# A change to a kernel

A Trainium2 kernel in raw Bass. Each change is traced through the code before it is run; then its result is given, and at the end why.

## The inputs

From the reference program:

~~~python
kernel_name = 'mk_adaln_d1_jaxref_r8_ed8d82'
~~~

The reference program's inputs, by name, type and shape:

~~~text
L0_attn_x: float32 [1, 1024, 256]
L0_attn_Wq: float32 [256, 256]
L0_attn_bq: float32 [256]
L0_attn_Wk: float32 [256, 256]
L0_attn_bk: float32 [256]
L0_attn_Wv: float32 [256, 256]
L0_attn_bv: float32 [256]
L0_attn_Wo: float32 [256, 256]
L0_attn_bo: float32 [256]
L0_attn_slopes: float32 [16]
L0_ffn_router_w: float32 [16, 256]
L0_ffn_expert_bias: float32 [16]
L0_ffn_gate_proj: float32 [16, 256, 224]
L0_ffn_up_proj: float32 [16, 256, 224]
L0_ffn_down_proj: float32 [16, 224, 256]
L0_c: float32 [1, 256]
L0_wmod: float32 [256, 1536]
~~~

## The kernel

This version passes the check below. Parts that the changes do not touch are left out, as marked.

~~~python
from contextlib import ExitStack
import numpy as np
import concourse.bass as bass
from concourse import mybir
F32 = mybir.dt.float32
BF16 = mybir.dt.bfloat16
U32 = mybir.dt.uint32
I32 = mybir.dt.int32
ALU = mybir.AluOpType
ACT = mybir.ActivationFunctionType
AX_X = mybir.AxisListType.X
P = 128
T = 1024
NT = T // P
E = 256
KE = E // P
H = 16
D = E // H
G = 4
QG = T // G
H_LOOP = 14
N_SUM = H_LOOP * NT
CH = 512
NCH = T // CH
TC = CH // P
NU = NCH * NT
LN_EPS = 1e-5
GATE_MIN = 0.25
HT = P // D
Q_PARTS = (0, 1, 0, 1, 2, 0)
K_PARTS = (0, 0, 1, 1, 0, 2)
R_MX = 4 * D
R_QK = 6 * D
# ... lines 34 to 38 left out
SLOTS = 2
# ... lines 40 to 43 left out
NX = 16
TOPK = 4
INTER = 224
IH = INTER // 2
WARM_LOAD = 14
WARM_GATHER = 10
NTAB = 48
OWN_DVE = (0, 2, 4, 6)
# ... lines 52 to 57 stand in the diff
    i = np.arange(P)[:, None]
    dist = -np.abs(i - (np.arange(W_DIST)[None, :] - DIST0)).astype(np.float32)
    c = (np.arange(P) % NT)[:, None]
    j = np.arange(T)[None, :]
    same = (j // P) == c
    alibi_key = np.where(same, 0, -np.abs(j - P * c)).astype(np.float32)
    alibi_sign = np.sign(np.arange(NT)[None, :] - c).astype(np.float32)
    pick = np.zeros((P, G * (D + 1)), np.float32)
    for g in range(G):
        for d in range(D + 1):
            pick[32 * g + d, (D + 1) * g + d] = 1.0
    t = np.arange(T)
    rows = [((t // P) % TC == k) * 1.0 for k in range(TC)]
    qrows = np.stack(rows * 3 + [r * (t % P) for r in rows] * 3)
    return {
        "ident": np.eye(P, dtype=np.float32),
        "dist": dist,
        "alibi_key": alibi_key,
        "alibi_sign": alibi_sign,
# ... lines 77 to 85 stand in the diff
def on_partitions(ap, n):
    return bass.AP(ap.tensor, ap.offset, [[0, n]] + [list(a) for a in ap.ap])
def adaln_block(nc, a, out):
    with ExitStack() as ctx:
        def sb(name, shape, dt=F32):
            return ctx.enter_context(nc.sbuf_tensor(name, shape, dt))
        def sem(name):
            return ctx.enter_context(nc.semaphore(name))
        def dram(name, shape, dt):
            return nc.dram_tensor(name, shape, dt, kind="Internal").ap()
        q_rows = dram("q_rows", [H, 6 * D, T], BF16)
        k_rows = dram("k_rows", [H, 6 * D, T], BF16)
        al_rows = dram("al_rows", [6, H * NT, T], BF16)
        os_rows = dram("os_rows", [H_LOOP, 2 * D, T], F32)
        inv_rows = dram("inv_rows", [H_LOOP, T], F32)
        xn_rows = dram("xn_rows", [T, E], F32)
        z_rows = dram("z_rows", [TOPK * T, E], F32)
        w_gu = sb("w_gu", [P, NX, KE, 2 * INTER])
        w_dn = sb("w_dn", [P, NX, 2, E])
        flat_gu = w_gu[:].rearrange("p x k n -> p (x k n)")
        flat_dn = w_dn[:].rearrange("p x k n -> p (x k n)")
        def carver(flat):
            used = [0]
            def carve(shape, dt=F32):
                n = int(np.prod(shape[1:])) * (1 if dt in (F32, U32, I32) else 2) // (1 if dt in (F32, U32, I32) else 4)
# ... lines 111 to 131 left out
        rw_raw = early([NX, E])
        x_sb = sb("x_sb", [P, NT, E])
        hT = sb("hT", [P, KE, T])
        wo_sb = sb("wo_sb", [P, KE, E])
        cond = sb("cond", [P, KE])
        cond_silu = sb("cond_silu", [P, KE])
        cond_bc = sb("cond_bc", [P, KE, P])
        modc = sb("modc", [P, 4, KE])
        gates = sb("gates", [P, 2, E])
        qk_bias = sb("qk_bias", [P, 2, KE])
        q_bias_s = sb("q_bias_s", [P, KE])
        v_bias = sb("v_bias", [P, E])
        o_bias = sb("o_bias", [P, E])
        x_bias = sb("x_bias", [P, NX])
        rwT = sb("rwT", [P, KE, NX])
        slopes = sb("slopes", [P, H])
# ... lines 148 to 154 stand in the diff
        mv = sb("mv", [P, NT, 2])
        std = sb("std", [P, NT])
        rstd = sb("rstd", [P, NT])
        al_sign = sb("al_sign", [P, NT])
        sign_part = sb("sign_part", [P, 3, NT], BF16)
        v_all = sb("v_all", [P, NT, E])
        q_st = sb("q_st", [P, SLOTS, T], BF16)
        k_st = sb("k_st", [P, NCH, SLOTS, T], BF16)
# ... lines 163 to 172 left out
        o_sb = sb("o_sb", [P, 2, QG])
        rsum = sb("rsum", [P, 2, G])
        attn_l = sb("attn_l", [P, 2, G, 2 * D])
        sum_c = sb("sum_c", [N_SUM, P])
        attT = sb("attT", [P, KE, T])
        inv = hT
        al_rest = attT[:, 0, :]
        xn = v_all
# ... lines 181 to 193 stand in the diff
        over = late([P, NX, NT])
        n_tiles = late([P, NX])
        ends = late([P, NX])
        starts = late([P, NX])
        pos = late([P, NT, TOPK])
# ... lines 199 to 209 stand in the diff
        exp_i = late([1, NTAB], I32)
        late = carver(probs[:].rearrange("p s n -> p (s n)"))
        xg = late([P, 4, E])
        xT = late([P, 2, KE, P])
        silu = late([P, 2, INTER])
        hid = late([P, 2, INTER])
        hidT = late([P, 2, 2, P])
# ... lines 217 to 224 stand in the diff
        z_sb += [v_all[:, TC * n:TC * n + TC, :].rearrange("p t e -> p (t e)") for n in range(2)]
        z_sb = [z.rearrange("p (j e) -> p j e", j=TOPK) for z in z_sb]
        ps = ctx.enter_context(nc.psum_tensor("ps", [P, 8, CH], F32))
        pick = route[:, 0:G * (D + 1)]
        ps_max = [ps[:, 2 * b:2 * b + 2, :] for b in range(2)]
        ps_st = [ps[:, 4 + b, :] for b in range(3)]
        ps_o = ps[:, 7, 0:QG]
        ps_m = ps[0:NT, 7, QG:QG + P]
        ps_ot = ps[:, 0, 0:2 * G * (D + 1)].rearrange("p (b g d) -> p b g d", b=2, g=G)
        ps_turn = [ps[P - 2 * D:P, 4 + n, :] for n in range(2)]
# ... lines 235 to 254 left out
        act_evac = sem("act_evac")
# ... lines 256 to 289 left out
        pv_done = sem("pv_done")
# ... lines 291 to 309 left out
        y1_ready = sem("y1_ready")
        x2_done = sem("x2_done")
        var2_done = sem("var2_done")
        stats_done = sem("stats_done")
        std2_done = sem("std2_done")
        rstd2_done = sem("rstd2_done")
        xn_done = [sem("xn_done0"), sem("xn_done1")]
        xn_stored = sem("xn_stored")
# ... lines 318 to 329 stand in the diff
        tab_parts = sem("tab_parts")
        tab_done = sem("tab_done")
        gathered = [sem(f"gathered{s}") for s in range(4)]
        xgT_ready = sem("xgT_ready")
        xT_act = sem("xT_act")
        xT_dve = sem("xT_dve")
        gu_ready = sem("gu_ready")
        silu2_done = sem("silu2_done")
        hid_done = sem("hid_done")
        hidT_ready = sem("hidT_ready")
        hidT_evac = sem("hidT_evac")
# ... lines 341 to 349 left out
        WQ, WK, MODA, XT, Q0, K0, WV, WO, MODB, GATE, V0, Q1, K1 = 0, 1, 2, 3, 7, 9, 11, 12, 13, 14, 15, 19, 21
        N_GROUPS = 23
        emptied_by = (["dve"] * 3 + ["act", "dve"] * 2 + ["act"] * 16)
        bank_of = [0, 1, 2, 3, 4, 5, 6, 7, 2, 3, 4, 5, 6, 2, 3, 4, 5, 6, 7, 4, 5, 6, 4]
        def count(group, engine):
            return sum(e == engine for e in emptied_by[:group + 1])
        def wait_emptied(eng, group):
            s = dve_evac if emptied_by[group] == "dve" else act_evac
# ... lines 358 to 362 left out
        def steps(step):
            for c in range(-2, H):
                step(c)
        def maxima(c, p):
            g, q = (c + 1, 6) if p == 0 else (c + 2, 2 * p - 2)
            return (g, q) if 0 <= g < H else None
        def own_unit(j):
            return NCH * j + j // TC
# ... lines 371 to 378 left out
        def store_term(eng, w, f, first, last, g):
            rows, part = ((q_rows, Q_PARTS[g]), (k_rows, K_PARTS[g]))[w]
            return eng.dma_start(rows[first:last, D * g:D * g + D, :],
                                 qk_part[D * first - P * f:D * last - P * f, w, f, part, :])
        @block.sync
        def _(sp):
# ... lines 385 to 388 left out
            sp.dma_start(ident[:], a["ident"]).then_inc(ident_in, 16)
# ... lines 390 to 400 left out
            sp.dma_start(q_st[R_QK:R_QK + R_AL], a["query_rows"].bitcast(BF16).unsqueeze(1).broadcast_to([R_AL, SLOTS, T])).then_inc(rows_in, 16)
            sp.dma_start(k_st[R_QK + R_AL:R_ALL].rearrange("p c s n -> p (c s) n"),
                         a["one_rows"].bitcast(BF16).unsqueeze(1).broadcast_to([R_M, NCH * SLOTS, T])).then_inc(rows_in, 16)
            def store_head(h, w):
                rows, p0 = (q_rows, k_rows)[w], D * h
                for k in range(2):
                    src = (qk_part[p0:p0 + D, 0, 0, 0:2, :] if w == 0 else
                           qk_part[p0:p0 + D, 1, 0, k:k + 1, :].broadcast_to([D, 2, T]))
                    sp.dma_start(rows[h, 2 * D * k:2 * D * k + 2 * D, :].rearrange("(g r) t -> r g t", g=2),
# ... lines 410 to 419 left out
            def load_st(h):
                s = h % SLOTS
                sp.dma_start(q_st[0:R_QK, s, :], q_rows[h]).then_inc(st_in[s], 16)
                for ch in range(NCH):
                    sp.dma_start(k_st[0:R_QK, ch, s, :], k_rows[h]).then_inc(st_in[s], 16)
            def load_al(h):
                s = h % SLOTS
                for ch in range(NCH):
                    sp.dma_start(k_st[R_QK:R_QK + R_AL, ch, s, :],
# ... lines 429 to 447 left out
            def store_o(h):
                sp.wait_ge(o_evac, h + 1)
                sp.dma_start(os_rows[h].rearrange("r (g n) -> g r n", g=G), o_sb[:, h % 2, :]).then_inc(o_stored[h % 2], 16)
            def place_rows(g):
                sp.wait_ge(m_done, g + 1)
                for r in range(R_M):
                    to = R_QK + R_AL + r
                    sp.dma_start(q_st[to:to + 1, g % SLOTS, :].rearrange("p (i x) -> p i x", i=NT),
                                 m_row[:, r, :]).then_inc(m_in, 16)
            def step(c):
                if c == H - 2:
                    store_o(c - 1)
                if 2 <= c + 1 < H:
# ... lines 461 to 469 left out
                if 0 <= c + 1 < H:
                    place_rows(c + 1)
                if 2 <= c + 3 < H:
                    if c == -1:
                        sp.wait_ge(qk_terms, 16 * 8)
                    if c + 3 == HT:
                        sp.wait_ge(qk_stored[2], 16 * 12)
                    sp.wait_ge(max_used, NT * c + 2 * NT)
                    load_max(c + 3)
                if c == -1:
# ... lines 480 to 485 stand in the diff
                             xn[:, TC * hf:TC * hf + TC, :]).then_inc(xn_stored, 16)
            for s in range(4):
                sp.wait_ge(scattered[s], 16 * len(range(s, MAX_TILES, 4)))
            for t in range(NT):
                sp.dma_start(z_sb[t], z_rows.rearrange("(j t p) e -> p t j e", p=P, j=TOPK)[:, t]).then_inc(z_in[t], 16)
            for t in range(NT):
                if t in SUM_DVE:
                    sp.wait_ge(acc_done, SUM_DVE.index(t) + 1)
# ... lines 494 to 498 left out
        def _(act):
# ... lines 500 to 513 left out
            for ch in range(NCH):
                g = XT + KE * ch
                act.wait_ge(pe_group, g + 1)
                act.activation(hT[:, 0, CH * ch:CH * ch + CH], ps[:, bank_of[g], :], ACT.Identity,
                               bias=modc[:, 0, 0:1], scale=modc[:, 1, 0:1]).then_inc(act_evac, 1)
            def evac_qk(n, g, w, f, ch):
# ... lines 520 to 523 left out
                act.activation(qk_f[:, n % 2], ps[:, bank_of[g], :], ACT.Identity, bias=bias,
                               scale=D ** -0.5 if w == 0 else 1.0).then_inc(act_evac, 1)
                act.wait_ge(act_evac, count(g, "act"))
                act.copy(qk_part[:, w, f, 0, CH * ch:CH * ch + CH], qk_f[:, n % 2]).then_inc(qk_first, 1)
            def second_part(n, w, f, ch):
                act.wait_ge(qk_rest, n + 1)
                act.copy(qk_part[:, w, f, 1, CH * ch:CH * ch + CH], qk_r[:, n % 2]).then_inc(qk_second, 1)
# ... lines 531 to 537 left out
            act.wait_ge(consts_in, 16 * 4)
            act.wait_ge(q_bias_done, 1)
            for n in range(4):
                evac_qk(n, Q0 + n, n // 2, 0, n % 2)
            for w in range(2, 4):
                act.wait_ge(pe_group, WV + w - 1)
                act.copy(wT[:, w].rearrange("p k f -> p (k f)"), ps[:, bank_of[WV + w - 2], :]).then_inc(act_evac, 1)
            act.wait_ge(dist_in, 16)
            act.wait_ge(slopes_in, 16)
            make_bias_t(0)
            act.wait_ge(pe_group, MODB + 1)
            act.copy(modc[:, 2:4, :].rearrange("p m k -> p (m k)"), ps[:, bank_of[MODB], 0:2 * KE]).then_inc(raw_mod, 1)
            act.copy(rwT[:].rearrange("p k n -> p (k n)"), ps[:, bank_of[MODB], 32:32 + KE * NX]).then_inc(act_evac, 1)
            act.wait_ge(pe_group, GATE + 1)
            act.copy(gates[:].rearrange("p g e -> p (g e)"), ps[:, bank_of[GATE], :]).then_inc(act_evac, 1)
            for g in range(4):
                act.wait_ge(pe_group, V0 + g + 1)
                act.copy(v_all[:, 2 * g:2 * g + 2, :].rearrange("p t e -> p (t e)"), ps[:, bank_of[V0 + g], :]).then_inc(act_evac, 1)
                act.wait_ge(qk_second, 4)
                for w in range(2):
                    store_term(act, w, 0, 2, HT, g).then_inc(qk_terms, 16)
            make_bias_t(1)
            call_table(ACT.Exp)
            for n in range(4, 8):
# ... lines 562 to 564 left out
            def part_rows(g):
# ... lines 566 to 568 left out
                act.copy(m_f[:], ps_m).then_inc(m_copied, 1)
# ... lines 570 to 572 left out
            def step(c):
                for u in range(NU):
                    j, ch = u // NCH, u % NCH
                    if c >= 0:
# ... lines 577 to 580 left out
                        if ch == 0 and 4 * c + (j - 4) // 2 + 1 > 0:
                            act.wait_ge(pv_done, 4 * c + (j - 4) // 2 + 1)
# ... lines 583 to 586 left out
                    if u == 3 and 1 <= c + 1 < H:
# ... lines 588 to 590 left out
            def evac_o(h):
                act.wait_ge(pv_done, 4 * h + 4)
                if h >= 2:
                    act.wait_ge(o_stored[h % 2], 16 * (h // 2))
                act.copy(o_sb[:, h % 2, :], ps_o).then_inc(o_evac, 1)
            steps(step)
            evac_o(H - 1)
            def root(hf):
                act.wait_ge(var2_done, hf + 1)
                act.activation(std[:, TC * hf:TC * hf + TC], std[:, TC * hf:TC * hf + TC], ACT.Sqrt).then_inc(std2_done, 1)
            call_table(ACT.Sqrt)
            act.wait_ge(turned, 1)
            act.copy(attT[P - 2 * D:P, 1, 0:CH], ps_turn[0]).then_inc(att_act, 1)
            root(0)
            act.wait_ge(rstd2_done, 1)
            for t in range(TC):
                act.activation(xn[:, t, :], x_sb[:, t, :], ACT.Identity, bias=shift2[:, t:t + 1],
                               scale=rstd[:, t:t + 1]).then_inc(xn_done[0], 1)
            root(1)
            for g in range(4):
                hf, k = g // KE, g % KE
# ... lines 612 to 617 stand in the diff
            call_table(ACT.Silu)
            def tile(i, c):
                k = 4 * i + c if isinstance(i, int) else None
                if k is None or k + 1 < MAX_TILES:
                    act.wait_ge(xgT_ready, at(i, c + 1) + 1)
                    if k is None or k + 1 >= 2:
                        act.wait_ge(gu_ready, at(i, c + 1) - 1)
                    act.activation(xT[:, (c + 1) % 2, 0, :], ps[:, 0, 0:P], ACT.Identity,
                                   bias=modc[:, 2, 0:1], scale=modc[:, 3, 0:1]).then_inc(xT_act, 1)
                if k is None or 0 <= k - 1 < MAX_TILES:
# ... lines 628 to 630 left out
                    act.copy(hidT[0:IH, (c - 1) % 2], ps[0:IH, 4 + (c - 1) % 2, 0:2 * P].rearrange("p (a n) -> p a n", a=2)).then_inc(hidT_evac, 1)
# ... lines 632 to 638 left out
            for t in SUM_POOL:
                act.wait_ge(z_in[t], 16)
                for j in range(TOPK):
# ... lines 642 to 644 left out
        def _(pool):
            pool.dma_start(al_sign[:], a["alibi_sign"]).then_inc(sign_in, 16)
            pool.dma_start(slope_hc[:], bass.AP(a["slopes"].tensor, a["slopes"].offset, [[1, H], [0, NT], [1, 1]])).then_inc(sign_in, 16)
            pool.dma_start(slopes[:], on_partitions(a["slopes"], P)).then_inc(slopes_in, 16)
            for n, b in enumerate(("bq", "bk")):
                pool.dma_start(qk_bias[:, n, :], a[b].rearrange("(k p) -> p k", p=P), allow_slow_non_contiguous=True).then_inc(consts_in, 16)
            pool.dma_start(v_bias[:], on_partitions(a["bv"], P)).then_inc(consts_in, 16)
            pool.dma_start(o_bias[:], on_partitions(a["bo"], P)).then_inc(consts_in, 16)
            pool.dma_start(x_bias[:], on_partitions(a["expert_bias"], P)).then_inc(late_in, 16)
            pool.dma_start(triangle[:].rearrange("p a b -> p (a b)"), a["triangle"].bitcast(BF16)).then_inc(late_in, 16)
            pool.dma_start(route[:], a["route"]).then_inc(late_in, 16)
            pool.memset(v_st[:], 0.0).then_inc(v_init, 1)
            pool.wait_ge(v_init, 1)
            pool.memset(v_st[:, :, :, D:2 * D], 1.0).then_inc(v_init, 1)
# ... lines 659 to 666 left out
            def stage_v(h):
                if h >= 2:
                    pool.wait_ge(pv_done, 4 * h - 4)
                pool.tensor_copy(v_st[:, h % 2, :, 0:D], v_all[:, :, D * h:D * h + D]).then_inc(v_staged, 1)
            chain = [0]
            def link(ins):
                chain[0] += 1
                ins.then_inc(pool_chain, 1)
                pool.wait_ge(pool_chain, chain[0])
# ... lines 676 to 698 left out
            for g in range(4):
                pool.wait_ge(act_evac, count(V0 + g, "act"))
                last = pool.tensor_tensor(v_all[:, 2 * g:2 * g + 2, :], v_all[:, 2 * g:2 * g + 2, :],
                                          v_bias[:].unsqueeze(1).broadcast_to([P, 2, E]), ALU.add)
# ... lines 703 to 720 left out
            pool.tensor_scalar(modc[:, 3, :], modc[:, 3, :], 1.0, None, ALU.add).then_inc(raw_mod, 1)
            def gate_signs():
                pool.wait_ge(act_evac, count(GATE, "act"))
                link(pool.tensor_scalar(gsign[:], gates[:], 0.0, 2.0, ALU.is_ge, ALU.mult))
                link(pool.tensor_scalar(gsign[:], gsign[:], -1.0, None, ALU.add))
# ... lines 726 to 728 left out
            def gate_output():
                link(pool.tensor_tensor(gates[:], gabs[:], gsign[:], ALU.mult))
                pool.wait_ge(act_evac, count(WO, "act"))
                pool.tensor_tensor(wo_sb[:], wT[:, 3], gates[:, 0:1, :].broadcast_to([P, KE, E]), ALU.mult).then_inc(wo_done, 1)
            def add_o_bias():
                link(pool.tensor_tensor(o_bias[:], o_bias[:], gates[:, 0, :], ALU.mult))
                pool.wait_ge(xh_done, NT)
                pool.tensor_tensor(x_sb[:], x_sb[:], o_bias[:].unsqueeze(1).broadcast_to([P, NT, E]), ALU.add).then_inc(xg_done, 1)
# ... lines 737 to 742 left out
            def join_heads():
                for s in range(2):
                    pool.wait_ge(o_stored[s], 16 * H_LOOP // 2)
                half = P // D
                pool.dma_start(sum_c[:], os_rows[:, D, :].rearrange("h (a n) -> h a n", n=P)).then_inc(sums_in, 16)
                pool.dma_start(attT[:, 0, :], os_rows[0:half, 0:D, :]).then_inc(att_in, 16)
                pool.dma_start(attT[0:D * (H_LOOP - half), 1, :], os_rows[half:H_LOOP, 0:D, :]).then_inc(att_in, 16)
# ... lines 750 to 752 left out
                for k, (first, last) in enumerate(((0, half), (half, H_LOOP))):
                    pool.dma_start(inv[0:(last - first) * D, k, :],
                                   inv_rows[first:last].unsqueeze(1).broadcast_to([last - first, D, T])).then_inc(att_in, 16)
            def step(c):
                if 1 <= c and c + 1 < H:
                    stage_v(c + 1)
                if 0 <= c and c + 3 < H:
                    make_bias_d(c + 3)
                if 1 <= c + 1 < H:
                    split_rows(c + 1)
                if 0 <= c and c + 3 < H:
                    make_bias_p(c + 3)
                if 0 <= c < 3:
                    pool.wait_ge(qk_split, 8)
                    for w in range(2):
                        for g in (2 * c, 2 * c + 1):
                            store_term(pool, w, 1, HT, H, g).then_inc(qk_stored[2], 16)
# ... lines 770 to 786 left out
                if c == H - 2:
# ... lines 788 to 790 left out
            def first_expert(c):
                return max(0, min(c, H - 3) - C_EXP) + max(0, c - H + 3) * 3
            steps(step)
            load_expert(H - 1)
# ... lines 795 to 802 left out
            def scatter(n):
                pool.wait_ge(y_evac, n + 1)
                pool.indirect_dma_start(z_rows, bass.IndirectOffsetOnAxis(ap=tab_i[:, n, 1:2].bitcast(U32), axis=0),
                                        y_sb[:, n % 4, :], None, bounds_check=TOPK * T - 1,
# ... lines 807 to 816 left out
            for n, t in enumerate(SUM_POOL):
                for j in range(TOPK):
                    pool.wait_ge(z_scaled, TOPK * n + j + 1)
                    ins = pool.tensor_tensor(x_sb[:, t, :], x_sb[:, t, :], z_sb[t][:, j, :], ALU.add)
                    if j < TOPK - 1:
# ... lines 822 to 824 left out
        def _(dve):
# ... lines 826 to 828 left out
            def link(ins):
                chain[0] += 1
                ins.then_inc(dve_chain, 1)
                dve.wait_ge(dve_chain, chain[0])
# ... lines 833 to 840 left out
            dve.tensor_scalar(std[:], mv[:, :, 1], LN_EPS, None, ALU.add).then_inc(var_done, 1)
# ... lines 842 to 846 left out
            for w in range(2):
                dve.wait_ge(pe_group, WQ + w + 1)
                dve.tensor_copy(wT[:, w].rearrange("p k f -> p (k f)"), ps[:, bank_of[WQ + w], :]).then_inc(dve_evac, 1)
# ... lines 850 to 855 left out
            dve.tensor_copy(al_part[:, 3:6, :].rearrange("p g (j n) -> p g j n", n=P),
                            sign_part[:].unsqueeze(3).broadcast_to([P, 3, NT, P])).then_inc(sign_done, 1)
            dve.wait_ge(pe_group, MODA + 1)
            dve.tensor_copy(modc[:, 0:2, :].rearrange("p m k -> p (m k)"), ps[:, bank_of[MODA], 0:2 * KE]).then_inc(dve_evac, 1)
            dve.wait_ge(dve_evac, MODA + 1)
            dve.tensor_scalar(modc[:, 1, :], modc[:, 1, :], 1.0, None, ALU.add).then_inc(mod_done, 1)
            dve.wait_ge(mod_done, 1)
            for ch in range(NCH):
                g = XT + KE * ch + 1
                dve.wait_ge(pe_group, g + 1)
                dve.tensor_scalar(hT[:, 1, CH * ch:CH * ch + CH], ps[:, bank_of[g], :], modc[:, 1, 1:2], modc[:, 0, 1:2],
                                  ALU.mult, ALU.add).then_inc(dve_evac, 1)
            dve.tensor_copy(cond_bc[:], cond_silu[:].unsqueeze(2).broadcast_to([P, KE, P])).then_inc(bc_done, 1)
            dve.wait_ge(consts_in, 16 * 4)
            dve.tensor_scalar(q_bias_s[:], qk_bias[:, 0, :], D ** -0.5, None, ALU.mult).then_inc(q_bias_done, 1)
# ... lines 871 to 879 left out
            def step(c):
                for p in range(NT // 2):
# ... lines 882 to 888 left out
                    if c == H - 2 and p == 3:
                        invert_sums()
                    if c == H - 1 and p == 2:
                        normalise_last(H - 2)
                    if c == H - 1 and p == 3:
                        dve.wait_ge(att_in, 16 * 4)
                        normalise(slice(0, P), 0)
                        normalise(slice(0, P - 2 * D), 1)
            def row_max(g, q):
# ... lines 898 to 905 left out
                dve.tensor_tensor_reduce(
                    junk[:, n % 2, :], ps_max[n % 2].rearrange("p b n -> p (b n)"), bias_t[:, g % 2, off:off + T], 1.0, -3.0e38,
                    ALU.add, ALU.max, mx[:, g % 2, q:q + 1]).then_inc(max_used, 1)
            def own_tile(c, j):
# ... lines 910 to 914 left out
                dve.tensor_tensor(bank[:, t * P:t * P + P], bank[:, t * P:t * P + P], bias_d[:, c % D_SLOTS, :],
                                  ALU.add).then_inc(own_done, 1)
# ... lines 917 to 919 left out
            def normalise_last(h):
                dve.wait_ge(ot_ready, h - H_LOOP + 1)
                link(dve.reciprocal(rsum[:], ps_ot[:, :, :, D]))
                n = D * (h - H_LOOP)
                dve.tensor_tensor(attn_l[:, :, :, n:n + D], ps_ot[:, :, :, 0:D],
                                  rsum[:].unsqueeze(3).broadcast_to([P, 2, G, D]), ALU.mult).then_inc(att_last, 1)
# ... lines 926 to 928 left out
            normalise_last(H - 1)
            dve.wait_ge(turned, 2)
            dve.tensor_copy(attT[P - 2 * D:P, 1, CH:T], ps_turn[1]).then_inc(att_dve, 1)
            dve.wait_ge(xg_done, 1)
            def residual(t):
                dve.wait_ge(y1_ready, t + 1)
                dve.tensor_tensor(x_sb[:, t, :], ps[:, y1_banks[t % 4], 0:E], x_sb[:, t, :], ALU.add).then_inc(x2_done, 1)
                dve.wait_ge(x2_done, t + 1)
                dve.bn_stats(stats[:, t, :], x_sb[:, t, :]).then_inc(stats_done, 1)
            def variance(hf):
                dve.wait_ge(stats_done, TC * hf + TC)
                for n in range(TC * hf, TC * hf + TC):
                    last = dve.bn_aggr(mv[:, n, :], stats[:, n, :])
                link(last)
                dve.tensor_scalar(std[:, TC * hf:TC * hf + TC], mv[:, TC * hf:TC * hf + TC, 1], LN_EPS, None,
                                  ALU.add).then_inc(var2_done, 1)
# ... lines 945 to 954 left out
            residual(7)
            variance(1)
            dve.wait_ge(std2_done, 2)
            link(dve.reciprocal(rstd[:, TC:NT], std[:, TC:NT]))
            for t in range(TC, NT):
                dve.tensor_scalar(xn[:, t, :], x_sb[:, t, :], mv[:, t, 0:1], rstd[:, t:t + 1],
                                  ALU.subtract, ALU.mult).then_inc(xn_done[1], 1)
            col = [G * (D + 1)]
# ... lines 963 to 974 stand in the diff
                link(last)
                for t in range(TC * hf, TC * hf + TC):
                    last = dve.max_index(top8_i[:, t, :], top8[:, t, :], logits[:, t, :])
                link(last)
                r = slice(TC * hf, TC * hf + TC)
# ... lines 980 to 987 stand in the diff
            link(dve.tensor_reduce(top_s, top_e, AX_X, ALU.add))
            link(dve.reciprocal(top_s, top_s))
            dve.tensor_tensor(top_w, top_e, top_s.unsqueeze(2).broadcast_to([P, NT, TOPK]), ALU.mult).then_inc(w_top_done, 1)
            dve.wait_ge(before_ready, 1)
            counts = ps[:, 3, 0:NX]
            link(dve.tensor_tensor(over, counts.unsqueeze(2).broadcast_to([P, NX, NT]),
                                   c_sizes.unsqueeze(1).broadcast_to([P, NX, NT]), ALU.is_gt))
            link(dve.tensor_reduce(n_tiles, over, AX_X, ALU.add))
            dve.memset(starts, 1.0)
            link(dve.tensor_copy(before, ps[:, 2, 0:P].rearrange("p (t x) -> p t x", t=NT)))
# ... lines 998 to 1027 stand in the diff
            dve.wait_ge(tab_parts, 1)
            link(dve.scalar_tensor_tensor(out=tab_f, in0=ps[:, 4, NTAB:2 * NTAB], scalar=float(P), in1=tab_f,
# ... lines 1030 to 1035 stand in the diff
                    dve.wait_ge(xgT_ready, at(i, c + 1) + 1)
                    if k is None or k + 1 >= 2:
                        dve.wait_ge(gu_ready, at(i, c + 1) - 1)
                    dve.tensor_scalar(xT[:, (c + 1) % 2, 1, :], ps[:, 1, 0:P], modc[:, 3, 1:2], modc[:, 2, 1:2],
                                      ALU.mult, ALU.add).then_inc(xT_dve, 1)
                if k is None or 0 <= k < MAX_TILES:
                    dve.wait_ge(silu2_done, at(i, c) + 1)
                    if k is None or k >= 2:
                        dve.wait_ge(hidT_ready, at(i, c) - 1)
# ... lines 1045 to 1053 left out
            for t in SUM_DVE:
                dve.wait_ge(z_in[t], 16)
                for j in range(TOPK):
                    ins = dve.scalar_tensor_tensor(out=x_sb[:, t, :], in0=z_sb[t][:, j, :], scalar=top_w[:, t, j:j + 1],
                                                   in1=x_sb[:, t, :], op0=ALU.mult, op1=ALU.add)
                    if j < TOPK - 1:
# ... lines 1060 to 1062 left out
        def _(pe):
            def group(g):
                b = bank_of[g]
                if b in bank_of[:g]:
                    wait_emptied(pe, max(n for n in range(g) if bank_of[n] == b))
                return ps[:, b, :]
            def transpose_w(w, g):
                pe.wait_ge(w_in[w], 16)
                b = group(g)
                for k in range(KE):
                    for f in range(KE):
                        last = pe.transpose(b[:, k * E + f * P:k * E + f * P + P],
                                            w_raw[:, w, f, k * P:k * P + P], ident[:])
# ... lines 1076 to 1083 left out
            def project_t(g, w, f, ch, k):
                b = group(g) if k == 0 else ps[:, bank_of[g], :]
                ins = pe.matmul(b, wT[:, w, k, f * P:f * P + P], hT[:, k, CH * ch:CH * ch + CH],
# ... lines 1087 to 1089 left out
            def later_group(n):
                if n == 0:
                    pe.wait_ge(wmod_in[1], 16)
                    b = group(MODB)
                    modulations(b, 3, 2)
                    pe.wait_ge(router_in, 16)
                    for k in range(KE):
                        last = pe.transpose(b[:, 32 + k * NX:32 + k * NX + NX], rw_raw[:, k * P:k * P + P], ident[0:NX, 0:NX])
# ... lines 1098 to 1106 left out
                else:
                    pe.wait_ge(act_evac, count(WV, "act"))
                    b = group(V0 + n - 2)
                    for half in range(2):
                        t = 2 * (n - 2) + half
                        for k in range(KE):
                            last = pe.matmul(b[:, half * E:half * E + E], hT[:, k, t * P:t * P + P], wT[:, 2, k, :],
# ... lines 1114 to 1119 left out
            keep_warm(WARM_LOAD, bank_of[Q0])
# ... lines 1121 to 1126 left out
            for n in range(4):
# ... lines 1128 to 1130 left out
                for t in range(TC):
                    last = pe.transpose(b[:, t * P:t * P + P], xh[:, TC * ch + t, k * P:k * P + P], ident[:])
                last.then_inc(pe_group, 1)
            for g0, w in ((Q0, 0), (K0, 1)):
                for ch in range(NCH):
                    pe.wait_ge(act_evac, count(XT + KE * ch, "act"))
# ... lines 1137 to 1144 left out
            def project_rest(count):
                for s in range(projected[0], projected[0] + count):
                    n, k = s // KE, s % KE
                    project_t(Q1 + n, n // NCH, 1, n % NCH, k)
                projected[0] += count
            def step(c):
                if c == 0:
                    pe.wait_ge(act_evac, count(N_GROUPS - 1, "act"))
                    pe.wait_ge(rows_in, 16 * 2)
                    pe.wait_ge(late_in, 16 * 3)
                for p in range(NT // 2):
# ... lines 1156 to 1159 left out
                    if p == 1 and 0 <= c + 1 < H:
# ... lines 1161 to 1173 left out
                    if c == H - 1 and p == 1:
                        merge_o(H - 2)
            def scores(g, q):
                n, s = NT * g + q, g % 2
                if n == 0:
                    pe.wait_ge(dve_evac, count(N_GROUPS - 1, "dve"))
                    pe.wait_ge(act_evac, count(GATE, "act"))
# ... lines 1181 to 1184 left out
                for r in range(2):
                    k = slice(R_MX * r, R_MX * r + R_MX)
                    last = pe.matmul(ps_max[n % 2][:, r, :], qx[k, s, q * P:q * P + P], kx[k, s, :], start=True, stop=True)
                last.then_inc(max_ready, 1)
            def scores_t(c, j, ch):
                s, u = c % SLOTS, NCH * j + ch
# ... lines 1191 to 1199 left out
                for g in range(G):
                    r = j * P + 32 * g
                    last = pe.matmul(ps_st[n % 3][32 * g:32 * g + 32, :], k_st[0:R_ALL, ch, s, r:r + 32],
                                     q_st[0:R_ALL, s, CH * ch:CH * ch + CH], start=True, stop=not own)
                if own:
                    t = j % TC
                    for g in range(G):
                        last = pe.matmul(ps_st[n % 3][32 * g:32 * g + 32, t * P:t * P + P], ident[:, 32 * g:32 * g + 32],
                                         bias_d[:, c % D_SLOTS, :], start=False, stop=True)
                last.then_inc(st_ready, 1)
            def sum_pv(c, pair):
                if pair == 0:
                    pe.wait_ge(v_staged, c + 1)
                    pe.wait_ge(m_copied, min(H, c + 2))
# ... lines 1214 to 1216 left out
                for j in (2 * pair, 2 * pair + 1):
                    for g in range(G):
                        last = pe.matmul(ps_o[32 * g:32 * g + 32], v_st[:, c % 2, j, :], probs[:, j % 4, QG * g:QG * g + QG],
                                         start=(j == 0), stop=(j == NT - 1))
                last.then_inc(pv_done, 1)
            def rows_t(g):
                pe.wait_ge(max_used, NT * g + NT)
                if g == 0:
                    pe.wait_ge(act_evac, count(V0 + 3, "act"))
                elif g >= 2:
                    pe.wait_ge(o_evac, g - 1)
                pe.transpose(ps_m, mx[:, g % 2, :], ident[:]).then_inc(mT_ready, 1)
            def merge_o(h):
                pe.wait_ge(o_evac, h + 1)
                if h == H - 1:
# ... lines 1232 to 1240 left out
            sum_pv(H - 1, 3)
# ... lines 1242 to 1245 left out
            merge_o(H - 1)
            pe.wait_ge(att_last, 2)
            for t in range(NT):
                g, b = t // 2, t % 2
                last = pe.matmul(ps_turn[t // TC][:, t % TC * P:t % TC * P + P], attn_l[:, b, g, :], ident[:],
# ... lines 1251 to 1253 left out
            pe.wait_ge(att_done, 2)
            for t in range(NT):
                if t == 0:
                    pe.wait_ge(att_act, 1)
                if t == TC:
                    pe.wait_ge(att_dve, 1)
                if t >= 4:
                    pe.wait_ge(x2_done, t - 3)
# ... lines 1262 to 1280 stand in the diff
                pe.matmul(ps[:, 2, n * NX:P], triangle[:, 1, :], flat_mask[:, 0:P - n * NX], start=(n == 1), stop=False,
                          skip_group_check=True)
            pe.matmul(ps[:, 2, 0:P], triangle[:, 0, :], flat_mask, start=False, stop=True, skip_group_check=True)
# ... lines 1284 to 1296 stand in the diff
            def expert(i, c):
                return pe.value_load(exp_i[0:1, bass.ds(at(i, c), 1)], min_val=0, max_val=NX - 1)
            def tile(i, c):
                k = 4 * i + c if isinstance(i, int) else None
                if k is None or 0 <= k < MAX_TILES:
                    e = expert(i, c)
                if k is None or k + 1 < MAX_TILES:
                    s = (c + 1) % 4
                    pe.wait_ge(gathered[s], (i + (c + 1) // 4) * 16 + 16)
                    if k is None or k + 1 >= 1:
                        pe.wait_ge(xT_act, at(i, c + 1))
                        pe.wait_ge(xT_dve, at(i, c + 1))
                    for kk in range(KE):
                        last = pe.transpose(ps[:, kk, 0:P], xg[:, s, kk * P:kk * P + P], ident[:])
                    last.then_inc(xgT_ready, 1)
                if k is None or 0 <= k - 1 < MAX_TILES:
# ... lines 1313 to 1315 left out
                    for kk in range(2):
                        last = pe.transpose(ps[0:IH, 4 + (c - 1) % 2, kk * P:kk * P + P],
                                            hid[:, (c - 1) % 2, kk * IH:kk * IH + IH], ident[:])
# ... lines 1319 to 1345 left out
def kernel(**inputs):
# ... lines 1347 to 1349 left out
    arrays = {short: np.ascontiguousarray(inputs[name]) for short, name in _INPUTS.items()}
    arrays["x"] = arrays["x"].reshape(T, E)
# ... lines 1352 to 1357 left out
    return r.results[0]["out_0"].reshape(1, T, E)
~~~

## The check

Each version is built for the chip and then run in the instruction-level simulator with its race detector on. The run must end, and the outputs must be finite and agree with the reference within bounds. A version can fail by a data race, a semaphore race, a deadlock, NaN or inf, wrong values, a read of memory that it has not written, or a refusal by the build. The simulator fills memory that was never written with NaN and refuses most reads of bytes that still belong to an earlier tile.

## Change 1, to the kernel above

~~~diff
--- before.py
+++ after.py
@@ -52,6 +52,7 @@
 SUM_DVE = (0, 1, 3, 4, 6, 7)
 SUM_POOL = (2, 5)
 MAX_TILES = (T * TOPK + NX * (P - 1)) // P
+CODES = (NT * np.arange(TOPK)[None, :] + np.arange(NT)[:, None]).reshape(-1)
 def host_constants():
     def bf16_bits(a):
         return (np.ascontiguousarray(a, np.float32).view(np.uint32) >> 16).astype(np.uint16)
@@ -77,9 +78,10 @@
         "query_rows": bf16_bits(qrows),
         "one_rows": bf16_bits(-np.ones((R_M, T))),
         "triangle": bf16_bits(np.concatenate([np.triu(np.ones((P, P)), 1), np.ones((P, P))], 1)),
+        "lo_rep": bf16_bits(np.repeat(np.arange(P), NT * TOPK)),
+        "hi_rep": bf16_bits(np.concatenate([np.repeat(np.arange(NTAB), NT * TOPK), CODES])),
         "route": np.concatenate([pick] + [np.broadcast_to(r, (P, r.shape[-1])) for r in (
-            np.arange(NX), P * np.arange(NT), np.arange(NTAB), np.arange(P),
-            np.arange(1, P + 1)[:, None], (NT * np.arange(TOPK)[None, :] + np.arange(NT)[:, None]).reshape(-1))
+            np.arange(NX), P * np.arange(NT), np.arange(1, P + 1)[:, None])
             for r in [np.asarray(r).reshape(-1 if np.ndim(r) == 1 else P, *([] if np.ndim(r) == 1 else [-1]))]],
             1).astype(np.float32),
     }
@@ -148,7 +150,7 @@
         slope_hc = sb("slope_hc", [P, 1])
         ident = sb("ident", [P, P])
         triangle = sb("triangle", [P, 2, P], BF16)
-        route = sb("route", [P, G * (D + 1) + NX + NT + NTAB + P + 1 + NT * TOPK])
+        route = sb("route", [P, G * (D + 1) + NX + NT + 1])
         dist = sb("dist", [P, W_DIST])
         table_call = sb("table_call", [1, 8])
         stats = sb("stats", [P, NT, 6])
@@ -181,13 +183,15 @@
         late = carver(bias_t[:].rearrange("p s n -> p (s n)"))
         shift2 = late([P, TC])
         logits = late([P, NT, NX])
+        scores_x = late([P, NCH, P])
         top8 = late([P, NT, 8])
         top8_i = late([P, NT, 8], U32)
         top_i = late([P, NT, TOPK])
         top_w = late([P, NT, TOPK])
         top_e = late([P, NT, TOPK])
         top_s = late([P, NT])
-        hot = late([P, NT, TOPK, NX])
+        hot = late([P, NT, TOPK, NX], BF16)
+        pairs = late([P, NT, 2, NX], BF16)
         hot_a = late([P, NT, TOPK, NX])
         mask = late([P, NT, NX], BF16)
         before = late([P, NT, NX])
@@ -199,11 +203,10 @@
         pos_i = late([P, NT, TOPK], I32)
         lo_i = late([P, NT, TOPK], I32)
         hi_i = late([P, NT, TOPK], I32)
-        lo_f = late([P, NT, TOPK])
-        hi_f = late([P, NT, TOPK])
+        lo_b = late([P, NT, TOPK], BF16)
+        hi_b = late([P, NT, TOPK], BF16)
         tab_f = late([P, NTAB])
         tab_e = late([P, NTAB])
-        slots_b = late([P, P], BF16)
         tab_i = late([P, NTAB, 2], I32)
         ended = late([NTAB, NX])
         exp_f = late([NTAB, 1])
@@ -217,8 +220,10 @@
         y_sb = late([P, 4, E])
         tab_n = NT * TOPK
         late = carver(probs[:].rearrange("p s n -> p (s n)"))
-        hot_lo = late([P, tab_n, P], BF16)
-        hot_hi = late([P, 2, tab_n, NTAB], BF16)
+        hot_lo = late([P, P, tab_n], BF16)
+        hot_hi = late([P, 2, NTAB, tab_n], BF16)
+        lo_rep = k_st[:].rearrange("p c s n -> p (c s n)")
+        hi_rep = q_st[:].rearrange("p s n -> p (s n)")[:, 0:(NTAB + 1) * tab_n]
         z_sb = [k_st[:, s].rearrange("p s n -> p (s n)").bitcast(F32) for s in range(NCH)]
         z_sb += [v.rearrange("p s n -> p (s n)").bitcast(F32) for v in (q_st[:], qx[:])]
         z_sb += [hT[:, k, :] for k in range(KE)]
@@ -318,12 +323,15 @@
         xnT_ready = sem("xnT_ready")
         xnT_evac = sem("xnT_evac")
         logits_ready = sem("logits_ready")
+        lt_ready = sem("lt_ready")
+        lt_evac = [sem(f"lt_evac{n}") for n in range(NCH)]
         top_shift = sem("top_shift")
         top_exp = sem("top_exp")
         w_top_done = sem("w_top_done")
         mask_done = sem("mask_done")
         before_ready = sem("before_ready")
         hot_done = sem("hot_done")
+        rep_in = sem("rep_in")
         table_ready = sem("table_ready")
         exp_col = sem("exp_col")
         exp_row = sem("exp_row")
@@ -480,6 +488,9 @@
                     sp.wait_ge(qk_split, 4)
                     store_terms(1, 2, HT, (4, 5))
             steps(step)
+            sp.wait_ge(pv_done, 4 * H)
+            sp.dma_start(lo_rep, on_partitions(a["lo_rep"].bitcast(BF16), P)).then_inc(rep_in, 16)
+            sp.dma_start(hi_rep, on_partitions(a["hi_rep"].bitcast(BF16), P)).then_inc(rep_in, 16)
             for hf in range(NCH):
                 sp.wait_ge(xn_done[hf], TC)
                 sp.dma_start(xn_rows.rearrange("(t p) e -> p t e", p=P)[:, TC * hf:TC * hf + TC, :],
@@ -612,6 +623,8 @@
                 act.wait_ge(xnT_ready, g + 1)
                 act.activation(hT[:, k, CH * hf:CH * hf + CH], ps[:, 4 + g, :], ACT.Identity,
                                bias=modc[:, 2, k:k + 1], scale=modc[:, 3, k:k + 1]).then_inc(xnT_evac, 1)
+            act.wait_ge(lt_ready, 2)
+            act.copy(scores_x[:, 1, :], ps[:, 1, 0:P]).then_inc(lt_evac[1], 1)
             call_table(ACT.Exp)
             act.wait_ge(top_shift, 1)
             act.activation(top_e, top_w, ACT.Exp).then_inc(top_exp, 1)
@@ -963,12 +976,14 @@
             def consts(n):
                 col[0] += n
                 return route[:, col[0] - n:col[0]]
-            c_experts, c_sizes, c_tiles, c_slots, c_token, c_code = (consts(n) for n in (NX, NT, NTAB, P, 1, NT * TOPK))
+            c_experts, c_sizes, c_token = (consts(n) for n in (NX, NT, 1))
+            dve.wait_ge(lt_ready, 1)
+            dve.tensor_copy(scores_x[:, 0, :], ps[:, 0, 0:P]).then_inc(lt_evac[0], 1)
             dve.wait_ge(late_in, 16 * 3)
             for hf in range(NCH):
                 dve.wait_ge(logits_ready, hf + 1)
                 link(dve.tensor_tensor(logits[:, TC * hf:TC * hf + TC, :],
-                                       ps[:, hf, 0:TC * NX].rearrange("p (t x) -> p t x", t=TC),
+                                       ps[:, hf, P:2 * P].rearrange("p (t x) -> p t x", t=TC)[:, :, 0:NX],
                                        x_bias[:].unsqueeze(1).broadcast_to([P, TC, NX]), ALU.add))
                 for t in range(TC * hf, TC * hf + TC):
                     last = dve.max(top8[:, t, :], logits[:, t, :])
@@ -980,8 +995,8 @@
                 link(dve.tensor_copy(top_i[:, r], top8_i[:, r, 0:TOPK]))
                 link(dve.tensor_tensor(hot[:, r], top_i[:, r].unsqueeze(3).broadcast_to([P, TC, TOPK, NX]),
                                        c_experts.unsqueeze(1).unsqueeze(1).broadcast_to([P, TC, TOPK, NX]), ALU.is_equal))
-                link(dve.tensor_reduce(before[:, r], hot[:, r].rearrange("p t j x -> p t x j"), AX_X, ALU.add))
-                dve.tensor_copy(mask[:, r], before[:, r]).then_inc(mask_done, 1)
+                link(dve.tensor_tensor(pairs[:, r], hot[:, r, 0:2], hot[:, r, 2:4], ALU.add))
+                dve.tensor_tensor(mask[:, r], pairs[:, r, 0], pairs[:, r, 1], ALU.add).then_inc(mask_done, 1)
             dve.tensor_tensor(top_w, top8[:, :, 0:TOPK], top8[:, :, 0:1].broadcast_to([P, NT, TOPK]),
                               ALU.subtract).then_inc(top_shift, 1)
             dve.wait_ge(top_exp, 1)
@@ -998,30 +1013,35 @@
             link(dve.tensor_tensor_scan(ends, starts, n_tiles, 0.0, ALU.mult, ALU.add))
             link(dve.tensor_tensor(starts, ends, n_tiles, ALU.subtract))
             link(dve.tensor_scalar(starts, starts, float(P), None, ALU.mult))
-            link(dve.tensor_scalar(ended, ends[0:NTAB], c_token[0:NTAB], None, ALU.is_lt))
-            link(dve.tensor_reduce(exp_f, ended, AX_X, ALU.add))
-            dve.tensor_scalar(exp_f, exp_f, float(NX - 1), None, ALU.min).then_inc(exp_col, 1)
             link(dve.tensor_tensor(before, before, starts.unsqueeze(1).broadcast_to([P, NT, NX]), ALU.add))
             link(dve.tensor_tensor(hot_a, hot, before.unsqueeze(2).broadcast_to([P, NT, TOPK, NX]), ALU.mult))
             link(dve.tensor_reduce(pos, hot_a, AX_X, ALU.add))
             link(dve.tensor_copy(pos_i, pos))
             dve.tensor_scalar(hi_i, pos_i, 7, None, ALU.logical_shift_right)
             link(dve.tensor_scalar(lo_i, pos_i, P - 1, None, ALU.bitwise_and))
-            dve.tensor_copy(hi_f, hi_i)
-            link(dve.tensor_copy(lo_f, lo_i))
-            link(dve.tensor_copy(slots_b, c_slots))
-            dve.tensor_tensor(hot_hi[:, 0], hi_f.rearrange("p t j -> p (t j)").unsqueeze(2).broadcast_to([P, tab_n, NTAB]),
-                              c_tiles.unsqueeze(1).broadcast_to([P, tab_n, NTAB]), ALU.is_equal).then_inc(hot_done, 1)
+            dve.tensor_copy(hi_b, hi_i)
+            link(dve.tensor_copy(lo_b, lo_i))
+            dve.wait_ge(rep_in, 32)
+            part = tab_n // 4
+            def low(n):
+                r = slice(part * n, part * n + part)
+                dve.tensor_tensor(hot_lo[:, :, r], lo_b.rearrange("p t j -> p (t j)")[:, r].unsqueeze(1).broadcast_to([P, P, part]),
+                                  lo_rep.rearrange("p (s n) -> p s n", n=tab_n)[:, :, r], ALU.is_equal).then_inc(hot_done, 1)
+            rep = hi_rep.rearrange("p (s n) -> p s n", n=tab_n)
+            dve.tensor_tensor(hot_hi[:, 0], hi_b.rearrange("p t j -> p (t j)").unsqueeze(1).broadcast_to([P, NTAB, tab_n]),
+                              rep[:, 0:NTAB], ALU.is_equal).then_inc(hot_done, 1)
+            low(0)
             dve.wait_ge(hot_done, 1)
-            dve.tensor_tensor(hot_hi[:, 1], hot_hi[:, 0], c_code.unsqueeze(2).broadcast_to([P, tab_n, NTAB]),
+            dve.tensor_tensor(hot_hi[:, 1], hot_hi[:, 0], rep[:, NTAB:NTAB + 1].broadcast_to([P, NTAB, tab_n]),
                               ALU.mult).then_inc(hot_done, 1)
-            dve.wait_ge(hot_done, 2)
+            low(1)
+            dve.wait_ge(hot_done, 3)
             dve.tensor_scalar(hot_hi[:, 0], hot_hi[:, 0], c_token, None, ALU.mult).then_inc(hot_done, 1)
-            for n in range(tab_n):
-                dve.tensor_scalar(hot_lo[:, n, :], slots_b, lo_f[:, n // TOPK, n % TOPK:n % TOPK + 1], None,
-                                  ALU.is_equal).then_inc(hot_done, 1)
-            dve.wait_ge(exp_row, 1)
-            dve.tensor_copy(exp_i, ps[0:1, 5, 0:NTAB])
+            low(2)
+            low(3)
+            link(dve.tensor_scalar(ended, ends[0:NTAB], c_token[0:NTAB], None, ALU.is_lt))
+            link(dve.tensor_reduce(exp_f, ended, AX_X, ALU.add))
+            dve.tensor_scalar(exp_f, exp_f, float(NX - 1), None, ALU.min).then_inc(exp_col, 1)
             dve.wait_ge(table_ready, 1)
             dve.tensor_copy(tab_f, ps[:, 4, 0:NTAB])
             dve.tensor_scalar(tab_e, ps[:, 4, 0:NTAB], 0.0, 2.0 * TOPK * T, ALU.is_equal, ALU.mult).then_inc(tab_parts, 1)
@@ -1030,6 +1050,8 @@
                                           op0=ALU.mult, op1=ALU.add))
             link(dve.scalar_tensor_tensor(out=tab_i[:, :, 1], in0=tab_f, scalar=-1.0, in1=tab_e, op0=ALU.add, op1=ALU.add))
             dve.tensor_scalar(tab_i[:, :, 0], tab_i[:, :, 1], T - 1, None, ALU.bitwise_and).then_inc(tab_done, 1)
+            dve.wait_ge(exp_row, 1)
+            dve.tensor_copy(exp_i, ps[0:1, 5, 0:NTAB])
             def tile(i, c):
                 k = 4 * i + c if isinstance(i, int) else None
                 if k is None or k + 1 < MAX_TILES:
@@ -1262,19 +1284,31 @@
                 if t >= 3:
                     project_o(t, 0)
                 project_o(t, 1).then_inc(y1_ready, 1)
-            for hf in range(NCH):
-                pe.wait_ge(xn_done[hf], TC)
+            def turn_xn(hf, k):
+                for t in range(TC):
+                    last = pe.transpose(ps[:, 4 + KE * hf + k, t * P:t * P + P], xn[:, TC * hf + t, k * P:k * P + P], ident[:])
+                last.then_inc(xnT_ready, 1)
+            def route_t(hf):
+                pe.wait_ge(xnT_evac, KE * hf + KE)
                 for k in range(KE):
                     for t in range(TC):
-                        last = pe.transpose(ps[:, 4 + KE * hf + k, t * P:t * P + P], xn[:, TC * hf + t, k * P:k * P + P], ident[:])
-                    last.then_inc(xnT_ready, 1)
-            for hf in range(NCH):
-                pe.wait_ge(xnT_evac, KE * hf + KE)
-                for t in range(TC):
-                    for k in range(KE):
-                        last = pe.matmul(ps[:, hf, t * NX:t * NX + NX], hT[:, k, (TC * hf + t) * P:(TC * hf + t) * P + P],
-                                         rwT[:, k, :], start=(k == 0), stop=(k == KE - 1))
-                last.then_inc(logits_ready, 1)
+                        last = pe.matmul(ps[32 * t:32 * t + 2 * NX, hf, 0:P], rwT[:, k, :].unsqueeze(1).broadcast_to([P, 2, NX]),
+                                         hT[:, k, (TC * hf + t) * P:(TC * hf + t) * P + P],
+                                         start=(k == 0), stop=(k == KE - 1))
+                last.then_inc(lt_ready, 1)
+            def turn_route(hf):
+                pe.wait_ge(lt_evac[hf], 1)
+                pe.transpose(ps[:, hf, P:2 * P], scores_x[:, hf, :], ident[:]).then_inc(logits_ready, 1)
+            pe.wait_ge(xn_done[0], TC)
+            for k in range(KE):
+                turn_xn(0, k)
+            route_t(0)
+            pe.wait_ge(xn_done[1], TC)
+            turn_xn(1, 0)
+            turn_route(0)
+            turn_xn(1, 1)
+            route_t(1)
+            turn_route(1)
             pe.wait_ge(mask_done, NCH)
             flat_mask = mask.rearrange("p t x -> p (t x)")
             for n in range(1, NT):
@@ -1284,13 +1318,14 @@
             for n in range(NT):
                 last = pe.matmul(ps[:, 3, 0:NX], triangle[:, 1, :], mask[:, n, :], start=(n == 0), stop=(n == NT - 1))
             last.then_inc(before_ready, 1)
+            for n in range(tab_n):
+                if n % (tab_n // 4) == 0:
+                    pe.wait_ge(hot_done, (5, 5, 6, 7)[n // (tab_n // 4)])
+                last = pe.matmul(ps[:, 4, 0:2 * NTAB], hot_lo[:, :, n], hot_hi[:, :, :, n], start=(n == 0),
+                                 stop=(n == tab_n - 1))
+            last.then_inc(table_ready, 1)
             pe.wait_ge(exp_col, 1)
             pe.transpose(ps[0:1, 5, 0:NTAB], exp_f, ident[0:NTAB, 0:NTAB]).then_inc(exp_row, 1)
-            for n in range(tab_n):
-                pe.wait_ge(hot_done, 4 + n)
-                last = pe.matmul(ps[:, 4, 0:2 * NTAB], hot_lo[:, n, :], hot_hi[:, :, n, :], start=(n == 0),
-                                 stop=(n == tab_n - 1))
-            last.then_inc(table_ready, 1)
             keep_warm(WARM_GATHER, 6)
             pe.wait_ge(tab_done, 1)
             pe.wait_ge(w_done, 16 * 3 * NX)
~~~

### Trace

1. The diff, in order.
 - `CODES`, `lo_rep`, `hi_rep` are new host arrays; `route` loses the NTAB, P and code columns.
 - `scores_x` and `pairs` are new in the bias_t carve. `hot`, `lo_b`, `hi_b` become BF16 and `slots_b` goes.
 - `hot_lo`/`hot_hi` are relaid with the pair index innermost. `lo_rep` aliases k_st and `hi_rep` aliases q_st.
 - Semaphores `lt_ready`, `lt_evac[2]`, `rep_in` are new.
 - sp: two DMAs after `pv_done`. act: one copy out of bank 1.
 - dve: copy out of bank 0, logits from columns P:2P, mask by pair adds, one-hots in quarters, exp_f moved, the `exp_i` copy moved behind `tab_done`.
 - pe: routing with the weights stationary, table loop by quarters, exp transpose after the table.

2. Host arrays. `route` is 68+16+8+1 = 93 wide, matching `G * (D + 1) + NX + NT + 1`; `consts` takes NX, NT, 1 in that order. `lo_rep` holds 128*32 = 4096 values and k_st holds 2*2*1024 = 4096. `hi_rep` holds 48*32+32 = 1568 and q_st offers 2048. Values reach 127, 47 and 31, all exact in bf16. CODES for (t, j) is 8j+t, flattened as t*4+j, the order of `p t j`. Sizes and values agree.

3. Carves. hot_lo takes 128*32*2 = 8192 B and hot_hi 2*48*32*2 = 6144 B, as before. In bias_t: +1024 scores_x, -1024 hot, +512 pairs, -128 lo/hi, -256 slots_b, a net +128 B. The length of bias_t is in left-out lines, so no total can be formed; the growth is small.

4. Can the rep DMAs overwrite live k_st or q_st? `sp.wait_ge(pv_done, 4 * H)` is 64, the increment of `sum_pv(H - 1, 3)`. The scores_t matmuls precede it on PE, and the Trainium skill's TensorE page states that matmuls complete in program order. Closed for the PE readers. DVE reads behind `dve.wait_ge(rep_in, 32)`, two full 16s. z_sb reuse comes after the scatters, which need tab_done, which needs table_ready, which needs hot_done 7.

5. Routing groups. For t=0, k=0 the output is partitions 0:32 of bank hf, columns 0:128; for t=3 it is 96:128. With k outer and t inner, four groups are open in one bank, but in four quadrants. The skill's PSUM page makes zero regions bank by quadrant, so each start clears only its own bits. All 128 partitions are written because the weights are repeated to 32 columns, so `scores_x` copies no unwritten bytes. The transpose puts score (t, x) at column P+32t+x, and the `[:, :, 0:NX]` view with t=4 has step 32. Correct.

6. Does route_t(0) write bank 0 while DVE still reads y1 there? It now runs before the wait on `xn_done[1]`. But `pe.wait_ge(xnT_evac, 2)` needs ACT evacuations that stand after `root(1)`, which waits var2_done 2, which follows residual(7) on DVE. Closed. turn_xn(1, k) uses banks 6 and 7, behind xn_done[1].

7. Deadlock there? PE: turn_xn(1,0), then turn_route(0) waits lt_evac[0], which DVE gives after lt_ready 1, already issued. turn_xn(1,1) then feeds ACT g=3; route_t(1) gives lt_ready 2; ACT gives lt_evac[1]. Progress holds. DVE reads bank 0 and ACT bank 1, and each transpose into the bank waits for the copy from it.

8. One-hots. Increments of hot_done: hi0=1, low0=2, hi1=3, low1=4, scaled hi0=5, low2=6, low3=7. hi1 waits 1; scaling waits 3, after the read of hi0. PE at n=0 waits 5, n=8 waits 5, n=16 waits 6, n=24 waits 7. All operands are ready at each point; n=31 ends the group with stop. The mask is two adds of 0/1 values, linked between, exact in bf16.

9. The expert table. exp_col is given before DVE waits table_ready; PE finishes the table, then transposes exp_f into bank 5 and gives exp_row. No cycle.

10. Who orders the readers of `exp_i`? Before the change the copy `dve.tensor_copy(exp_i, ps[0:1, 5, 0:NTAB])` stood ahead of the table work whose last instruction increments tab_done. Now the sequence is `.then_inc(tab_done, 1)`, `dve.wait_ge(exp_row, 1)`, `dve.tensor_copy(exp_i, ...)`, with no increment on the copy. The reader is `pe.value_load(exp_i[0:1, bass.ds(at(i, c), 1)], ...)`. PE passes `pe.wait_ge(tab_done, 1)`, which says nothing of a copy issued later.

11. Does a later wait cover it for tile 0? For k=-1, `0 <= k` fails, so no load; k+1=0 waits gathered[0] and, `k + 1 >= 1` being false, skips xT_dve. The gather depends on the table, not on exp_i. For k=0, `e = expert(i, c)` is the first statement, ahead of `pe.wait_ge(xT_dve, at(i, c + 1))`. The first DVE increment after the copy is that of xT_dve, and PE waits for it only after the load. The calls and the tail of tile are left out, but the printed lines give no edge from the copy to the load. PE's transpose and exp_row order only PE before DVE.

12. Weighing. Routing, one-hots and the aliased rep buffers close, the bank 0 reuse through root(1). The unclosed place is exp_i: a DVE write and a PE read of SBUF with no semaphore between them. In time the gather probably lets the copy land first, so values would likely be right, yet a race detector goes by order, not by time. The forecast is a data race on exp_i; the remaining doubt is whether a hidden wait or an untracked register load hides it.

Verdict before the run: it fails with a data race (chance of passing: 24 in 100).

### Result

The version was refused by the build.

~~~text
AssertionError: matmul: the stationary operand (lhsT) lowers to [[32, 128], [0, 2], [1, 16]], which must be a [K, M] pattern with exactly one free dimension (got 3 dims including the partition dim); slice or rearrange lhsT so its free dims merge (the compiler back end: "RHS AP can only have one free dimension")
  line 1391, in kernel: adaln_block(nc, aps, out)
  line 1084, in adaln_block: @block.tensor
  line 1305, in _: route_t(0)
  line 1295, in route_t: last = pe.matmul(ps[32 * t:32 * t + 2 * NX, hf, 0:P], rwT[:, k, :].unsqueeze(1).broadcast_to([P, 2, NX]),
~~~

## Trying a fix

The message refuses the stationary operand of `route_t(0)`. `rwT[:, k, :]` has row length KE * NX = 32 and 16 unit-step columns; `.unsqueeze(1).broadcast_to([P, 2, NX])` puts a dimension `[0, 2]` before `[1, 16]`. A step of 0 cannot merge with it, so two free dimensions remain where one is allowed. The change's new matmul line set this off. A repair can supply 32 adjacent weight columns, still filling each quadrant that `scores_x` copies; widening `rwT` and repeating the weights in ACT's copy does so. Another changed stationary operand, `hot_lo[:, :, n]`, has one free dimension. Separately, steps 10 and 11 found the copy into `exp_i` unordered before PE's `value_load`; the copy should increment `tab_done` and PE wait for 2.

~~~diff
--- before.py
+++ after.py
@@ -146,5 +146,5 @@
         o_bias = sb("o_bias", [P, E])
         x_bias = sb("x_bias", [P, NX])
-        rwT = sb("rwT", [P, KE, NX])
+        rwT = sb("rwT", [P, KE, 2 * NX])
         slopes = sb("slopes", [P, H])
         slope_hc = sb("slope_hc", [P, 1])
@@ -559,5 +559,6 @@
             act.wait_ge(pe_group, MODB + 1)
             act.copy(modc[:, 2:4, :].rearrange("p m k -> p (m k)"), ps[:, bank_of[MODB], 0:2 * KE]).then_inc(raw_mod, 1)
-            act.copy(rwT[:].rearrange("p k n -> p (k n)"), ps[:, bank_of[MODB], 32:32 + KE * NX]).then_inc(act_evac, 1)
+            act.copy(rwT[:].rearrange("p k (r n) -> p k r n", r=2),
+                     ps[:, bank_of[MODB], 32:32 + KE * NX].rearrange("p (k n) -> p k n", k=KE).unsqueeze(2).broadcast_to([P, KE, 2, NX])).then_inc(act_evac, 1)
             act.wait_ge(pe_group, GATE + 1)
             act.copy(gates[:].rearrange("p g e -> p (g e)"), ps[:, bank_of[GATE], :]).then_inc(act_evac, 1)
@@ -1052,5 +1053,5 @@
             dve.tensor_scalar(tab_i[:, :, 0], tab_i[:, :, 1], T - 1, None, ALU.bitwise_and).then_inc(tab_done, 1)
             dve.wait_ge(exp_row, 1)
-            dve.tensor_copy(exp_i, ps[0:1, 5, 0:NTAB])
+            dve.tensor_copy(exp_i, ps[0:1, 5, 0:NTAB]).then_inc(tab_done, 1)
             def tile(i, c):
                 k = 4 * i + c if isinstance(i, int) else None
@@ -1293,5 +1294,5 @@
                 for k in range(KE):
                     for t in range(TC):
-                        last = pe.matmul(ps[32 * t:32 * t + 2 * NX, hf, 0:P], rwT[:, k, :].unsqueeze(1).broadcast_to([P, 2, NX]),
+                        last = pe.matmul(ps[32 * t:32 * t + 2 * NX, hf, 0:P], rwT[:, k, :],
                                          hT[:, k, (TC * hf + t) * P:(TC * hf + t) * P + P],
                                          start=(k == 0), stop=(k == KE - 1))
@@ -1328,5 +1329,5 @@
             pe.transpose(ps[0:1, 5, 0:NTAB], exp_f, ident[0:NTAB, 0:NTAB]).then_inc(exp_row, 1)
             keep_warm(WARM_GATHER, 6)
-            pe.wait_ge(tab_done, 1)
+            pe.wait_ge(tab_done, 2)
             pe.wait_ge(w_done, 16 * 3 * NX)
             def expert(i, c):
~~~

The stationary operand becomes one run of 32 columns, and ACT writes both copies from the same 32 PSUM columns under the same increment. `rwT` grows by 128 bytes per partition while `route` shrank by 832. PE now waits for the `exp_i` copy, whose inputs PE has already issued, so no cycle forms. The second `tab_done` increment follows the first on DVE, so waits for 1 stay safe. Risks are left-out readers and a later fault so far hidden. Chance of passing: 77 in 100.

The patched version passed the check.

The run confirms that the widened `rwT` is accepted and that the whole patched version passes; it was not run on a chip. The patch cures the refusal and keeps the change's plan, giving up 128 bytes per partition. The second `tab_done` increment was not tested without the other hunks, so neither its need nor its effect is proven alone. A semaphore of its own for the `exp_i` copy would serve as well.

## Why change 1 failed

The build's message gives the rule for a matmul without `perf_mode=DoubleRow`, as here: a stationary operand may have one free dimension beside the partition dimension, so its free dimensions must merge. Two of more than one element each merge only where the outer step equals the inner step times the inner count. Here the outer step is 0 and that product is 16. Before the change `rwT[:, k, :]` was the moving operand, a plain 16-element run, and `hT` was stationary. For `exp_i`, a wait covers only what precedes the increment it counts; formerly the copy stood ahead of `tab_done`.

On a chip. The build refuses this version, so no program exists and nothing reaches a chip.

The trace in hindsight. Step 5 went wrong. It says "All 128 partitions are written because the weights are repeated to 32 columns" and counts quadrants and output columns, but never writes out the access pattern of the stationary operand. It took for granted that this broadcast view may be loaded as weights. Step 12 carries the error on: it counts the routing among the closed places and forecasts a data race, where the build refuses the version before any run. The steps could be computed beforehand from the printed lines; the rule on one free dimension had to be known.

Steps 10 and 11 name a second place, the `exp_i` copy behind `tab_done`. The build refused the version first, so no run shows what the race detector would have said of it. The patched version adds the missing edge, and its pass agrees with that reading without proving it.

The byte sum in step 3 and the `hot_done` counts in step 8 recount correctly.

To carry over. When a change gives a matmul a new stationary operand, by swapping the operands or in another way, write out the lowered [step, count] list of the new stationary operand and check that its free dimensions merge into one; a zero-step broadcast beside a run of more than one element at a nonzero step does not.
